# A change to a kernel

A Trainium2 kernel in raw Bass. Each change is traced through the code before it is run; then its result is given, and at the end why.

## The inputs

From the reference program:

~~~python
kernel_name = 'mk_seq_postln_d2_jaxref_r8_168c80'
~~~

The reference program's inputs, by name, type and shape:

~~~text
L0_attn_x: float32 [4, 512, 256]
L0_attn_wq: float32 [256, 256]
L0_attn_wk: float32 [256, 64]
L0_attn_wv: float32 [256, 64]
L0_attn_wo: float32 [256, 256]
L0_ffn_gate_w: float32 [256, 8]
L0_ffn_w1: float32 [8, 256, 128]
L0_ffn_b1: float32 [8, 128]
L0_ffn_w2: float32 [8, 128, 256]
L0_ffn_b2: float32 [8, 256]
L0_ffn_shared_w1: float32 [256, 256]
L0_ffn_shared_b1: float32 [256]
L0_ffn_shared_w2: float32 [256, 256]
L0_ffn_shared_b2: float32 [256]
L1_attn_Wq: float32 [256, 1536]
L1_attn_Wk: float32 [256, 1536]
L1_attn_Wv: float32 [256, 384]
L1_attn_Wb: float32 [256, 12]
L1_attn_Wa: float32 [256, 12]
L1_attn_Wg: float32 [256, 384]
L1_attn_Wo: float32 [384, 256]
L1_attn_conv_wq: float32 [1536, 4]
L1_attn_conv_wk: float32 [1536, 4]
L1_attn_conv_wv: float32 [384, 4]
L1_attn_A_log: float32 [12]
L1_attn_dt_bias: float32 [12]
L1_attn_norm_w: float32 [32]
L1_ffn_gate_w: float32 [16, 256]
L1_ffn_w_gate: float32 [16, 256, 176]
L1_ffn_w_up: float32 [16, 256, 176]
L1_ffn_w_down: float32 [16, 176, 256]
L1_ffn_sw_gate: float32 [256, 352]
L1_ffn_sw_up: float32 [256, 352]
L1_ffn_sw_down: float32 [352, 256]
~~~

## The kernel

This version passes the check below. Parts that the changes do not touch are left out, as marked.

~~~python
import numpy as np
from contextlib import ExitStack
import concourse.bass as bass
from concourse import mybir
F32 = mybir.dt.float32
BF16 = mybir.dt.bfloat16
ALU = mybir.AluOpType
ACT = mybir.ActivationFunctionType
AX = mybir.AxisListType
P = 128
BATCH, T, C = 4, 512, 256
NT = T // P
TILES = BATCH * NT
CK = C // P
EPS_LN = 1e-5
A_HEADS, A_KV, A_D, WINDOW = 16, 4, 16, 32
A_ROT = A_HEADS + A_KV
# ... lines 18 to 22 left out
NEG = -1.0e30
# ... lines 24 to 31 left out
    inv = (np.float32(1.0) / np.float32(10000.0) ** (np.arange(0, A_D, 2, dtype=np.float32) / np.float32(A_D))).astype(np.float32)
# ... lines 33 to 37 left out
    later = (w >= q // WINDOW * WINDOW) & (w <= q)
    first = np.where(q < WINDOW, w <= q, (w >= q // WINDOW * WINDOW - HALF) & (w <= q - HALF))
    later, first = (np.where(m, 0.0, NEG) for m in (later, first))
# ... lines 41 to 49 left out
def layer0_attention(nc, d):
    ctx, sems = ExitStack(), []
    with ctx:
        def sb(name, shape, dt=F32):
            return ctx.enter_context(nc.sbuf_tensor("a_" + name, shape, dt))
        def pb(name, shape, dt=F32):
            return ctx.enter_context(nc.psum_tensor("a_" + name, shape, dt))
        def sem(name):
            sems.append(nc.alloc_semaphore("a_" + name))
            return sems[-1]
        ident, identb = sb("ident", [P, P]), sb("identb", [P, P], BF16)
# ... lines 61 to 77 left out
        inv_z, scaled = sb("inv_z", [P, 2, NT, 4]), sb("scaled", [P, 2, NT, 4, A_D])
# ... lines 79 to 81 left out
        rstd, mhalf = sb("rstd", [P, NT]), sb("mhalf", [P, NT])
        TB = [pb(f"turn{n}", [P, T]) for n in range(2)]
        AB = [pb(f"acc{n}", [P, 2, T]) for n in range(2)]
        CB = [pb(f"out{n}", [P, T]) for n in range(2)]
        TBh = [t[:].bitcast(BF16) for t in TB]
        loaded, x_in, x_turned, xT_ready = sem("loaded"), sem("x_in"), sem("x_turned"), sem("xT_ready")
        projected, split, chain, v_copied = sem("projected"), sem("split"), sem("chain"), sem("v_copied")
# ... lines 89 to 94 left out
        var_ready, rstd_ready, ln_done, stored, ones = sem("var_ready"), sem("rstd_ready"), sem("ln_done"), sem("stored"), sem("ones")
# ... lines 96 to 179 left out
                def weigh(h):
                    pe.wait_ge(expd, 2 * A_HEADS * b + 2 * h + 2)
                    if h % 4 == 0 and h:
                        pe.wait_ge(ot_ready, 2 * A_KV * b + h // 2)
                    p0, p1 = probs[:, h % 2, 0, :], probs[:, h % 2, 1, :]
                    past = [p1[:, 0:T], p1[:, T:T + 384], p0[:, T:T + 256], p0[:, T + 256:T + 384]]
                    rows = slice(32 * (h % 4), 32 * (h % 4) + 32)
                    for j in range(NT):
                        nc.tensor.matmul(CB[0][rows, j * P:T], v_tile[:, j, h // 4, :], past[j], start=j == 0, stop=j == NT - 1)
                    for i in range(NT):
                        last = nc.tensor.matmul(CB[1][rows, i * P:(i + 1) * P], v_win[:, i, h // 4, :], p0[:, i * P:(i + 1) * P],
                                                start=True, stop=True)
                    last.then_inc(pv_done, 1)
# ... lines 193 to 396 left out
def layer0_experts(nc, d):
    ctx, sems = ExitStack(), []
    with ctx:
        def sb(name, shape, dt=F32):
            return ctx.enter_context(nc.sbuf_tensor("f_" + name, shape, dt))
        def pb(name, shape, dt=F32):
            return ctx.enter_context(nc.psum_tensor("f_" + name, shape, dt))
        def sem(name):
            sems.append(nc.alloc_semaphore("f_" + name))
            return sems[-1]
        ident = sb("ident", [P, P])
# ... lines 408 to 419 left out
        rstd, mhalf = sb("rstd", [P, NT]), sb("mhalf", [P, NT])
        TB = [pb(f"turn{n}", [P, T]) for n in range(2)]
        HB = [pb(f"hid{n}", [P, T]) for n in range(2)]
        YB = [pb(f"sum{n}", [P, NT, C]) for n in range(2)]
        loaded, x_in, x_turned, xT_ready, consts = sem("loaded"), sem("x_in"), sem("x_turned"), sem("xT_ready"), sem("consts")
        routed, shifted, exped, gated, g_turned, gT_ready = (sem(n) for n in ("routed", "shifted", "exped", "gated", "g_turned", "gT_ready"))
        hidden, gelued, summed, added, chain = (sem(n) for n in ("hidden", "gelued", "summed", "added", "chain"))
        var_ready, rstd_ready, ln_done, stored = (sem(n) for n in ("var_ready", "rstd_ready", "ln_done", "stored"))
# ... lines 428 to 470 left out
                def project(u):
                    chunks = range(F_SH) if u == 0 else [u + F_SH - 1]
                    pe.wait_ge(gelued, F_UNITS * b + chunks[-1] + 1)
                    pe.wait_ge(added, F_SUMS * b + max(u - 1, 0))
                    for t in range(NT):
                        for n in chunks:
                            last = nc.tensor.matmul(YB[u % 2][:, t, :], h[:, n % 4, t * P:(t + 1) * P], w2[:, n, :],
                                                    start=n == chunks[0], stop=u > 0)
                        if u == 0:
                            last = nc.tensor.matmul(YB[0][:, t, :], gatesT[:, t * P:(t + 1) * P], b2[:], start=False, stop=True)
                    last.then_inc(summed, 1)
# ... lines 482 to 580 left out
D_H, D_K, D_V, TAPS = 12, 128, 32, 4
KDIM, VDIM = D_H * D_K, D_H * D_V
VC = VDIM // P
CH = NT
EPS_L2, EPS_RMS = 1e-6, 1e-5
BLK = 16
NB = P // BLK
H = P // 2
# ... lines 589 to 598 left out
def layer1_projections(nc, d):
    ctx, sems = ExitStack(), []
    with ctx:
        def sb(name, shape, dt=F32):
            return ctx.enter_context(nc.sbuf_tensor("p_" + name, shape, dt))
        def pb(name, shape, dt=F32):
            return ctx.enter_context(nc.psum_tensor("p_" + name, shape, dt))
        def sem(name):
            sems.append(nc.alloc_semaphore("p_" + name))
            return sems[-1]
        NG = VDIM + 2 * D_H
        ident = sb("ident", [P, P])
        upto, after, ones = sb("upto", [P, P]), sb("after", [P, P]), sb("ones", [P, P])
        w = sb("w", [P, CK, NG])
        x, xT, hT = sb("x", [P, NT, C]), sb("xT", [P, CK, T]), sb("hT", [P, CK, TILES * P])
# ... lines 614 to 616 left out
        beta, g = sb("beta", [P, D_H, TILES]), sb("g", [P, D_H, TILES])
# ... lines 618 to 620 left out
        conv, vT, v_tok = sb("conv", [P, 2, T]), sb("vT", [P, BATCH, T]), sb("v_tok", [P, TILES, P])
        TB = [pb(f"turn{n}", [P, T]) for n in range(2)]
        GB = [pb(f"gate{n}", [P, T]) for n in range(2)]
        VB = [pb(f"val{n}", [P, T]) for n in range(2)]
        loaded, x_in, x_turned, xT_ready, projected, silued, copied, gated, stored = (
            sem(n) for n in ("loaded", "x_in", "x_turned", "xT_ready", "projected", "silued", "copied", "gated", "stored"))
        chain, achain, summed, decayed, out = (sem(n) for n in ("chain", "achain", "summed", "decayed", "out"))
        w_in, v_proj, v_scaled, v_conv, v_silu, v_turned, v_out, v_stored, hT_ready = (
            sem(n) for n in ("w_in", "v_proj", "v_scaled", "v_conv", "v_silu", "v_turned", "v_out", "v_stored", "hT_ready"))
# ... lines 630 to 702 left out
        def _(act):
# ... lines 704 to 712 left out
            with act.Fori(0, VC) as m:
                act.wait_ge(w_in, 32 * m + 32)
                def silu(b):
                    act.wait_ge(v_conv, BATCH * m + b + 1)
                    nc.scalar.activation(vT[:, b, :], conv[:, b % 2, :], ACT.Silu).then_inc(v_silu, 1)
# ... lines 718 to 746 left out
        def _(dve):
# ... lines 748 to 759 left out
            with dve.Fori(0, VC) as m:
                dve.wait_ge(v_stored, 16 * m)
                for b in range(BATCH):
                    dve.wait_ge(v_scaled, BATCH * m + b + 1)
                    for j in range(1, TAPS):
                        dst = conv[:, b % 2, j:T]
# ... lines 766 to 791 left out
            for n in range(SERIES - 1, 0, -1):
                link(nc.vector.scalar_tensor_tensor(z[:], z[:], 1.0 / (2 * n + 1), q[:], ALU.add, ALU.mult))
            link(nc.vector.scalar_tensor_tensor(z[:], z[:], 1.0, s[:], ALU.add, ALU.mult))
            link(nc.vector.scalar_tensor_tensor(z[:], z[:], 2.0, acc[:], ALU.mult, ALU.add))
            link(nc.vector.tensor_scalar(z[:], z[:], -1.0, None, ALU.mult))
# ... lines 797 to 802 stand in the diff
        def sb(name, shape, dt=F32):
            return ctx.enter_context(nc.sbuf_tensor("d_" + name, shape, dt))
        def pb(name, shape, dt=F32):
            return ctx.enter_context(nc.psum_tensor("d_" + name, shape, dt))
        def sem(name):
            sems.append(nc.alloc_semaphore("d_" + name))
            return sems[-1]
        ident, identb = sb("ident", [P, P]), sb("identb", [P, P], BF16)
        upto, after, ones1 = sb("upto", [P, P]), sb("after", [P, P]), sb("ones1", [P, 1])
        past, pair = sb("past", [P, CH, P], BF16), sb("pair", [P, P])
        hT = sb("hT", [P, CK, TILES * P])
        decays = sb("decays", [P, 3, D_H, TILES])
        beta, g = sb("beta", [P, D_H, TILES]), sb("g", [P, D_H, TILES])
# ... lines 816 to 824 stand in the diff
        g_upto = sb("g_upto", [P, 2, CH, P])
        decay = sb("decay", [P, 2, CH, P])
        AT, qkT = sb("AT", [P, 2, TILES, P]), sb("qkT", [P, 2, TILES, P])
        blk, prod = sb("blk", [P, BLK, BLK]), sb("prod", [P, BLK, BLK])
# ... lines 829 to 855 stand in the diff
        v_d, gate_d, o_d = (d[n].rearrange("(t p) (h c) -> h p t c", p=P, c=D_V) for n in ("v", "gate", "o"))
        a_blk, u_blk, l_blk = d["a_blk"], d["u_blk"], d["l_blk"]
# ... lines 858 to 876 stand in the diff
            for dst, src in ((ident[:], d["c_ident"]), (identb[:], d["c_identb"]), (upto[:], d["c_upto"]), (after[:], d["c_after"]),
# ... lines 878 to 914 stand in the diff
                sp.wait_ge(inv_out, 32 * n + 32)
                for j in range(NB):
# ... lines 917 to 991 stand in the diff
                for b in range(BATCH):
                    pe.wait_ge(x1_e, BATCH * n + b + 1)
                    times(b, U16, X1).then_inc(u1, 1)
                for b in range(BATCH):
                    pe.wait_ge(u1_e, 2 * BATCH * n + b + 1)
                    times(b, X1, U16).then_inc(u1, 1)
# ... lines 998 to 1000 left out
                for b in range(BATCH):
                    pe.wait_ge(x2_e, BATCH * n + b + 1)
                    times(b, U, X2).then_inc(u2, 1)
                for b in range(BATCH):
                    pe.wait_ge(u2_e, 2 * BATCH * n + b + 1)
                    times(b, X2, U).then_inc(u2, 1)
                for b in range(BATCH):
# ... lines 1008 to 1014 stand in the diff
                    pe.sem_inc(carrier)
                    for c in range(CH):
# ... lines 1017 to 1034 stand in the diff
                            last = nc.tensor.matmul(LB[3][:, b, 0:D_V], k_tok[:, b * CH + c, :], eps[:, b, :], start=True, stop=True)
                        last.then_inc(added, 1)
# ... lines 1037 to 1069 stand in the diff
                        ins.then_inc(done, 1)
                q = [slice(32 * j, 32 * (j + 1)) for j in range(4)]
                lo, hi = slice(0, H), slice(H, P)
                rows = [slice(b * CH, (b + 1) * CH) for b in range(BATCH)]
# ... lines 1074 to 1080 left out
                for b in range(BATCH):
                    act.wait_ge(u2, 2 * BATCH * n + BATCH + b + 1)
                    cut(U[:, rows[b], :], LB[b], q[0], q[1])
                    cut(U[:, rows[b], :], LB[b], q[2], q[3], u2_e)
                for b in range(BATCH):
                    act.wait_ge(x3, BATCH * n + b + 1)
                    cut(X3[:, rows[b], :], LB[b], hi, lo, x3_e, sign=-1.0)
# ... lines 1088 to 1175 stand in the diff
                    left = blk[:, r, None, r + 1:BLK].broadcast_to([P, m, m])
                    right = inv[:, r + 1:BLK, r + 1:BLK].rearrange("p t c -> p c t")
                    nc.vector.tensor_tensor(prod[:, 0:m, 0:m], left, right, ALU.mult).then_inc(bchain, 1)
                    dve.wait_ge(bchain, (2 * BLK - 3) * n + 2 * m - 1)
                    ins = nc.vector.tensor_reduce(inv[:, r, r + 1:BLK], prod[:, 0:m, 0:m], AX.X, ALU.add, negate=True)
                    if r:
                        ins.then_inc(bchain, 1)
                        dve.wait_ge(bchain, (2 * BLK - 3) * n + 2 * m)
# ... lines 1184 to 1190 stand in the diff
                    dec = decays[:, 1, n, b * CH:(b + 1) * CH]
                    nc.vector.tensor_tensor(k_tok[:, rows[b], :], LB[b][:], dec[:, :, None].broadcast_to([P, CH, P]), ALU.mult).then_inc(k_ready, 1)
                for b in range(BATCH):
                    dve.wait_ge(x1, BATCH * n + b + 1)
                    nc.vector.tensor_tensor(X1[:, rows[b], :], LB[b][:], pair[:, None, :].broadcast_to([P, CH, P]), ALU.mult).then_inc(x1_e, 1)
                for b in range(BATCH):
                    dve.wait_ge(u1, 2 * BATCH * n + b + 1)
                    nc.vector.tensor_tensor(L[:, rows[b], :], LB[b][:], L16[:, rows[b], :], ALU.add).then_inc(u1_e, 1)
# ... lines 1199 to 1221 stand in the diff
                            dve.wait_ge(s_dec, (CH - 2) * n + c)
                            nc.vector.tensor_tensor(S[:], LB[3][:, :, 0:D_V], S_decayed[:], ALU.add).then_inc(s_ready, 1)
                        else:
                            nc.vector.tensor_copy(S[:], LB[3][:, :, 0:D_V]).then_inc(s_ready, 1)
                        dve.wait_ge(added, (2 * CH - 1) * n + 2 * c + 2)
                    else:
                        dve.wait_ge(added, (2 * CH - 1) * n + 2 * c + 1)
                    if c:
# ... lines 1230 to 1251 stand in the diff
M_C = -(-M_I // P)
M_CS = -(-M_IS // P)
SLOT = 6
# ... lines 1255 to 1269 left out
def layer1_output(nc, d):
    ctx, sems = ExitStack(), []
    with ctx:
        def sb(name, shape, dt=F32):
            return ctx.enter_context(nc.sbuf_tensor("m_" + name, shape, dt))
        def pb(name, shape, dt=F32):
            return ctx.enter_context(nc.psum_tensor("m_" + name, shape, dt))
        def sem(name):
            sems.append(nc.alloc_semaphore("m_" + name))
            return sems[-1]
        ident, before, ones = sb("ident", [P, P]), sb("before", [P, P], BF16), sb("ones", [P, P], BF16)
# ... lines 1281 to 1286 left out
        y, x3, x3T = sb("y", [P, NT, C]), sb("x3", [P, NT, C]), sb("x3T", [P, CK, T])
# ... lines 1288 to 1290 left out
        rstd, mhalf = sb("rstd", [P, NT]), sb("mhalf", [P, NT])
# ... lines 1292 to 1308 left out
        TB = [pb(f"turn{n}", [P, T]) for n in range(2)]
        GB = [pb(f"hid{n}", [P, T]) for n in range(4)]
# ... lines 1311 to 1323 left out
        w_in = [sem(f"e_w_in{s}") for s in range(2)]
# ... lines 1325 to 1332 left out
        def later(n, least=1):
            return not isinstance(n, int) or n >= least
# ... lines 1335 to 1379 left out
        def _(pe):
            pe.wait_ge(loaded, LOADED)
            pe.wait_ge(consts, 8)
            def project(b):
# ... lines 1384 to 1387 left out
                for k in range(VC):
                    bank = (TB[0], TB[1], GB[0])[k]
# ... lines 1390 to 1481 left out
            def project(b):
                act.wait_ge(o_turned, b + 1)
                for k in range(VC):
                    nc.scalar.activation(oT[:, k, :], (TB[0], TB[1], GB[0])[k][:], ACT.Copy).then_inc(oT_ready, 1)
# ... lines 1486 to 1746 left out
~~~

## The check

Each version is built for the chip and then run in the instruction-level simulator with its race detector on. The run must end, and the outputs must be finite and agree with the reference within bounds. A version can fail by a data race, a semaphore race, a deadlock, NaN or inf, wrong values, a read of memory that it has not written, or a refusal by the build. The simulator fills memory that was never written with NaN and refuses most reads of bytes that still belong to an earlier tile. The race detector takes semaphore waits and drains, with what follows from them, as order. Queue order serves between TensorE's matmuls and transposes, except in the row-tile case below; on another engine it does not order a compute instruction's write after an earlier compute instruction's read, whatever the distance. It also counts as data races, when nothing orders them, two engines on one PSUM bank and 32-partition quadrant, reads included; two matmuls from different row tiles of one tiling mode into one bank and quadrant; and two Pool instructions in which different Q7 cores both read or both write the same 16 partitions, the cores being counted from each operand's start partition. A wait on an engine's compute instruction covers its earlier compute instructions. Most reads of SBUF or PSUM bytes last written under another tensor's name are refused, padding included.

## Change 1, to the kernel above

~~~diff
--- before.py
+++ after.py
@@ -797,6 +797,7 @@
             nc.vector.tensor_tensor(g[:], z[:], decay_rate[:, :, None].broadcast_to([P, D_H, TILES]), ALU.mult).then_inc(g_ready, 1)
     nc.clear_and_free_semaphores(sems)
     nc.all_engine_barrier()
+KQ_BUFS = 3
 def layer1_delta_rule(nc, d):
     ctx, sems = ExitStack(), []
     with ctx:
@@ -816,9 +817,9 @@
         power = sb("power", [P, 2, TILES])
         w = sb("w", [P, 2, 2, CK, P])
         cw = sb("cw", [P, 2, 2, TAPS])
-        v_h, gate_h = sb("v_h", [P, 2, TILES, D_V]), sb("gate_h", [P, 2, TILES, D_V])
+        v_h, gate_h = sb("v_h", [P, 3, TILES, D_V]), sb("gate_h", [P, 3, TILES, D_V])
         conv = sb("conv", [P, 2, T])
-        kq = sb("kq", [P, 2, 2, BATCH, T])
+        kq = sb("kq", [P, KQ_BUFS, 2, BATCH, T])
         squares = sb("squares", [P, 2, 2, T])
         norm2, norm = sb("norm2", [P, 2, TILES]), sb("norm", [P, 2, 2, TILES])
         a = sb("a", [P, 2, TILES])
@@ -829,27 +830,30 @@
         inv, invT = sb("inv", [P, BLK, BLK]), sb("invT", [P, BLK, BLK])
         U16, L16 = sb("U16", [P, TILES, P]), sb("L16", [P, TILES, P])
         U, L = sb("U", [P, TILES, P]), sb("L", [P, TILES, P])
-        X1, X2, X3 = sb("X1", [P, TILES, P]), sb("X2", [P, TILES, P]), sb("X3", [P, TILES, P])
+        X1, X2 = sb("X1", [P, TILES, P]), sb("X2", [P, TILES, P])
+        X3 = X1
         k_tok = sb("k_tok", [P, TILES, P])
         R = sb("R", [P, BATCH, D_V])
         S, S_decayed = sb("S", [P, BATCH, D_V]), sb("S_decayed", [P, BATCH, D_V])
         eps, from_S = sb("eps", [P, BATCH, D_V]), sb("from_S", [P, BATCH, D_V])
-        o, o2 = sb("o", [P, TILES, D_V]), sb("o2", [P, TILES, D_V])
+        o = sb("o", [P, TILES, D_V])
         mean2 = sb("mean2", [P, TILES])
         mhalf = sb("mhalf", [P, TILES])
         o_out = sb("o_out", [P, TILES, D_V])
+        o2 = o_out
         PB = [pb(f"prep{n}", [P, T]) for n in range(2)]
         DB, NB_ = pb("dec", [P, T]), pb("nrm", [P, 2, TILES])
         LB = [pb(f"rec{n}", [P, CH, P]) for n in range(4)]
-        (loaded, consts, w_in, v_in, proj, scaled, conved, silued, squared, norms, n_ready, pow_ready, gu_ready,
+        (loaded, consts, proj, scaled, conved, silued, squared, norms, n_ready, pow_ready, gu_ready,
          diff, decayed, kk, attn, blk_out, blk_in, inverted, inv_out, inv_back, k_turned, k_ready, x1, x1_e, u1, u1_e, x2,
-         x2_e, u2, u2_e, x3, x3_e, u3, u3_e, from_s, r_ready, solved, eps_ready, added, s_ready, o_ready, s_dec, mean_ready,
-         rms_ready, o_done, stored, chain, bchain, rchain) = (sem(n) for n in (
-            "loaded", "consts", "w_in", "v_in", "proj", "scaled", "conved", "silued", "squared", "norms", "n_ready", "pow_ready",
+         x2_e, u2, u2_e, x3, x3_e, u3, u3_e, from_k, from_q, r_ready, solved, eps_ready, added, s_ready, o_ready, s_dec, mean_ready,
+         rms_ready, o_done, stored, cchain, nchain, bchain, rchain) = (sem(n) for n in (
+            "loaded", "consts", "proj", "scaled", "conved", "silued", "squared", "norms", "n_ready", "pow_ready",
             "gu_ready", "diff", "decayed", "kk", "attn", "blk_out", "blk_in", "inverted", "inv_out",
             "inv_back", "k_turned", "k_ready", "x1", "x1_e", "u1", "u1_e", "x2", "x2_e", "u2", "u2_e", "x3", "x3_e", "u3",
-            "u3_e", "from_s", "r_ready", "solved", "eps_ready", "added", "s_ready", "o_ready", "s_dec", "mean_ready",
-            "rms_ready", "o_done", "stored", "chain", "bchain", "rchain"))
+            "u3_e", "from_k", "from_q", "r_ready", "solved", "eps_ready", "added", "s_ready", "o_ready", "s_dec", "mean_ready",
+            "rms_ready", "o_done", "stored", "cchain", "nchain", "bchain", "rchain"))
+        w_in, v_in = [sem(f"w_in{n}") for n in range(2)], [sem(f"v_in{n}") for n in range(3)]
         carrier, sp_carrier = sem("carrier"), sem("sp_carrier")
         wkq = [d["L1_attn_Wk"].rearrange("(k p) (h c) -> h p k c", p=P, c=P), d["L1_attn_Wq"].rearrange("(k p) (h c) -> h p k c", p=P, c=P)]
         cwkq = [d["L1_attn_conv_wk"].rearrange("(h p) c -> h p c", p=P), d["L1_attn_conv_wq"].rearrange("(h p) c -> h p c", p=P)]
@@ -858,19 +862,6 @@
         by_b = lambda t, c: t.rearrange("p (b c) v -> p b c v", b=BATCH)[:, :, c, :]
         def decays_of(which, n, c):
             return decays[:, which, n, :].rearrange("p (b c) -> p b c", b=BATCH)[:, :, c:c + 1].broadcast_to([P, BATCH, D_V])
-        def later(n, least=1):
-            return not isinstance(n, int) or n >= least
-        def steps(eng, names):
-            prepare, recur, invert = names
-            prepare(0, 0)
-            invert(0, 0)
-            with eng.Fori(0, D_H // 2 - 1) as i:
-                for s in range(2):
-                    prepare(2 * i + s + 1, 1 - s)
-                    recur(2 * i + s, s, True)
-            prepare(D_H - 1, 1)
-            recur(D_H - 2, 0, True)
-            recur(D_H - 1, 1, False)
         block = ctx.enter_context(nc.Block())
         @block.sync
         def _(sp):
@@ -878,37 +869,30 @@
                              (past[:], d["c_past"]), (pair[:], d["c_pair"]), (hT[:], d["hT"]), (decays[:], d["decays"]),
                              (beta[:], d["beta"]), (g[:], d["g"])):
                 sp.dma_start(dst, src).then_inc(loaded, 16)
-            def load_weights(n, s):
-                if later(n, 2):
+            def load_weights(n):
+                if n >= 2:
                     sp.wait_ge(conved, 8 * n - 8)
                     sp.sem_inc(sp_carrier)
                 for i in range(2):
-                    sp.dma_start(w[:, s, i, :, :], wkq[i][n, :, :, :]).then_inc(w_in, 16)
-                    sp.dma_start(cw[:, s, i, :], cwkq[i][n, :, :]).then_inc(w_in, 16)
-            def prepare(n, s):
-                if later(n, 2):
-                    sp.wait_ge(o_done, n - 1)
+                    sp.dma_start(w[:, n % 2, i, :, :], wkq[i][n, :, :, :]).then_inc(w_in[n % 2], 16)
+                    sp.dma_start(cw[:, n % 2, i, :], cwkq[i][n, :, :]).then_inc(w_in[n % 2], 16)
+            def load_values(n):
+                if n >= 3:
+                    sp.wait_ge(o_done, n - 2)
                     sp.sem_inc(sp_carrier)
-                sp.dma_start(v_h[:, s, :, :], v_d[n, :, :, :]).then_inc(v_in, 16)
-                sp.dma_start(gate_h[:, s, :, :], gate_d[n, :, :, :]).then_inc(v_in, 16)
+                sp.dma_start(v_h[:, n % 3, :, :], v_d[n, :, :, :]).then_inc(v_in[n % 3], 16)
+                sp.dma_start(gate_h[:, n % 3, :, :], gate_d[n, :, :, :]).then_inc(v_in[n % 3], 16)
+            def spread_blocks(n):
                 sp.wait_ge(attn, 8 * n + 8)
                 for j in range(NB):
                     r = slice(BLK * j, BLK * (j + 1))
-                    sp.dma_start(a_blk[j, :, :, :].rearrange("c s t -> s c t"), AT[r, s, :, r]).then_inc(blk_out, 16)
+                    sp.dma_start(a_blk[j, :, :, :].rearrange("c s t -> s c t"), AT[r, n % 2, :, r]).then_inc(blk_out, 16)
                 sp.wait_ge(blk_out, 16 * NB * (n + 1))
                 sp.sem_inc(sp_carrier)
-                if later(n):
+                if n:
                     sp.wait_ge(inverted, 2 * n)
                 sp.dma_start(blk[:].rearrange("p s t -> p (s t)"), a_blk.rearrange("j c s t -> (j c) (s t)")).then_inc(blk_in, 16)
-                if not isinstance(n, int) or n < D_H - 1:
-                    load_weights(n + 1, 1 - s)
-            def recur(n, s, follow):
-                if follow:
-                    invert(n + 1, 1 - s)
-                sp.wait_ge(o_done, n + 1)
-                sp.sem_inc(sp_carrier)
-                sp.dma_start(o_d[n, :, :, :], o_out[:]).then_inc(stored, 16)
-            def invert(n, s):
+            def gather_blocks(n):
                 sp.wait_ge(inverted, 2 * n + 2)
                 sp.dma_start(u_blk.rearrange("j c s t -> (j c) (s t)"), inv[:].rearrange("p s t -> p (s t)")).then_inc(inv_out, 16)
                 sp.dma_start(l_blk.rearrange("j c s t -> (j c) (s t)"), invT[:].rearrange("p s t -> p (s t)")).then_inc(inv_out, 16)
@@ -917,75 +901,89 @@
                     r = slice(BLK * j, BLK * (j + 1))
                     sp.dma_start(U16[r, :, r], u_blk[j, :, :, :].rearrange("c s t -> s c t")).then_inc(inv_back, 16)
                     sp.dma_start(L16[r, :, r], l_blk[j, :, :, :].rearrange("c s t -> s c t")).then_inc(inv_back, 16)
-            load_weights(0, 0)
-            steps(sp, (prepare, recur, invert))
+            def store(n):
+                sp.wait_ge(o_done, n + 1)
+                sp.sem_inc(sp_carrier)
+                sp.dma_start(o_d[n, :, :, :], o_out[:]).then_inc(stored, 16)
+            load_weights(0)
+            load_weights(1)
+            for n in range(3):
+                load_values(n)
+            spread_blocks(0)
+            gather_blocks(0)
+            load_weights(2)
+            spread_blocks(1)
+            for n in range(D_H):
+                if n + 3 < D_H:
+                    load_weights(n + 3)
+                if n + 1 < D_H:
+                    gather_blocks(n + 1)
+                store(n)
+                if n + 3 < D_H:
+                    load_values(n + 3)
+                if n + 2 < D_H:
+                    spread_blocks(n + 2)
             sp.wait_ge(stored, 16 * D_H)
         @block.tensor
         def _(pe):
             pe.wait_ge(loaded, 160)
-            pe.wait_ge(consts, 9)
-            def prepare(n, s):
-                pe.wait_ge(w_in, 64 * n + 64)
-                def sum_squares(b):
-                    if b == 0 and later(n):
-                        pe.wait_ge(n_ready, n)
-                    pe.wait_ge(squared, BATCH * n + b + 1)
-                    for i in range(2):
-                        for c in range(CH):
-                            last = nc.tensor.matmul(NB_[:, i, b * CH + c:b * CH + c + 1], squares[:, b % 2, i, c * P:(c + 1) * P], ones1[:],
-                                                    start=True, stop=True)
-                    last.then_inc(norms, 1)
+            pe.wait_ge(consts, 8)
+            def project(n, f):
+                b, i = f // 2, f % 2
+                if f == 0:
+                    pe.wait_ge(w_in[n % 2], 64 * (n // 2) + 64)
+                if f >= 2:
+                    pe.wait_ge(conved, 8 * n + f - 1)
+                elif n:
+                    pe.wait_ge(attn, 8 * n)
+                for k in range(CK):
+                    last = nc.tensor.matmul(PB[f % 2][:], w[:, n % 2, i, k, :], hT[:, k, b * T:(b + 1) * T], start=k == 0, stop=k == CK - 1)
+                last.then_inc(proj, 1)
+            def sum_squares(n, b):
+                if b == 0 and n:
+                    pe.wait_ge(n_ready, n)
+                pe.wait_ge(squared, BATCH * n + b + 1)
+                for i in range(2):
+                    for c in range(CH):
+                        last = nc.tensor.matmul(NB_[:, i, b * CH + c:b * CH + c + 1], squares[:, b % 2, i, c * P:(c + 1) * P], ones1[:],
+                                                start=True, stop=True)
+                last.then_inc(norms, 1)
+            def form(n):
+                sum_squares(n, 2)
+                sum_squares(n, 3)
                 for f in range(8):
-                    b, i = f // 2, f % 2
-                    if f >= 2:
-                        pe.wait_ge(conved, 8 * n + f - 1)
-                    elif later(n):
-                        pe.wait_ge(attn, 8 * n)
-                    for k in range(CK):
-                        last = nc.tensor.matmul(PB[f % 2][:], w[:, s, i, k, :], hT[:, k, b * T:(b + 1) * T], start=k == 0, stop=k == CK - 1)
-                    last.then_inc(proj, 1)
-                    if f in (5, 7):
-                        sum_squares(f // 2 - 2)
-                def differences(b):
-                    pe.wait_ge(gu_ready, BATCH * n + b + 1)
-                    if b or later(n):
-                        pe.wait_ge(decayed, BATCH * n + b)
-                    nc.tensor.matmul(DB[:], after[:], g_upto[:, b % 2, :, :].rearrange("p c t -> p (c t)"), start=True, stop=False)
-                    nc.tensor.matmul(DB[:], identb[:], past[:].rearrange("p c t -> p (c t)"), start=False, stop=True).then_inc(diff, 1)
-                def products(f):
                     b, c2 = f // 2, f % 2
+                    if c2 == 0:
+                        pe.wait_ge(gu_ready, BATCH * n + b + 1)
+                        if b or n:
+                            pe.wait_ge(decayed, BATCH * n + b)
+                        if b == 0 and 2 <= n:
+                            pe.wait_ge(o_ready, CH * (n - 1))
+                        nc.tensor.matmul(DB[:], after[:], g_upto[:, b % 2, :, :].rearrange("p c t -> p (c t)"), start=True, stop=False)
+                        nc.tensor.matmul(DB[:], identb[:], past[:].rearrange("p c t -> p (c t)"), start=False, stop=True).then_inc(diff, 1)
                     if f < 2:
                         pe.wait_ge(conved, 8 * n + 8)
-                        pe.wait_ge(silued, 8 * n + 2)
+                        pe.wait_ge(silued, 8 * n + 8)
                     else:
                         pe.wait_ge(attn, 8 * n + f - 1)
                     for c in range(2):
                         t0 = (2 * c2 + c) * P
-                        last = nc.tensor.matmul(PB[f % 2][:, 2 * c * P:2 * (c + 1) * P], kq[:, s, 0, b, t0:t0 + P], kq[:, s, :, b, t0:t0 + P],
-                                                start=True, stop=True)
+                        last = nc.tensor.matmul(PB[f % 2][:, 2 * c * P:2 * (c + 1) * P], kq[:, n % KQ_BUFS, 0, b, t0:t0 + P],
+                                                kq[:, n % KQ_BUFS, :, b, t0:t0 + P], start=True, stop=True)
                     last.then_inc(kk, 1)
-                differences(0)
-                products(0)
-                products(1)
-                sum_squares(2)
-                sum_squares(3)
-                for b in range(1, BATCH):
-                    differences(b)
-                    products(2 * b)
-                    products(2 * b + 1)
-            def recur(n, s, follow):
-                if later(n):
+            def times(b, left, right):
+                for c in range(CH):
+                    last = nc.tensor.matmul(LB[b][:, c, :], left[:, b * CH + c, :], right[:, b * CH + c, :], start=True, stop=True)
+                return last
+            def invert(n):
+                if n:
                     pe.wait_ge(o_ready, CH * n)
                 for b in range(BATCH):
                     for c in range(CH):
-                        last = nc.tensor.transpose(LB[b][:, c, :], kq[:, s, 0, b, c * P:(c + 1) * P], ident[:])
+                        last = nc.tensor.transpose(LB[b][:, c, :], kq[:, n % KQ_BUFS, 0, b, c * P:(c + 1) * P], ident[:])
                     last.then_inc(k_turned, 1)
                 pe.wait_ge(inv_back, 16 * 2 * NB * (n + 1))
-                def times(b, left, right):
-                    for c in range(CH):
-                        last = nc.tensor.matmul(LB[b][:, c, :], left[:, b * CH + c, :], right[:, b * CH + c, :], start=True, stop=True)
-                    return last
-                A = AT[:, s, :, :]
+                A = AT[:, n % 2, :, :]
                 for b in range(BATCH):
                     pe.wait_ge(k_ready, BATCH * n + b + 1)
                     times(b, A, L16).then_inc(x1, 1)
@@ -1008,7 +1006,7 @@
                     pe.wait_ge(u2_e, 2 * BATCH * n + BATCH + b + 1)
                     pe.sem_inc(carrier)
                     for c in range(CH):
-                        last = nc.tensor.matmul(LB[b][H:P, c, 0:H], AT[0:H, s, b * CH + c, H:P], L[0:H, b * CH + c, 0:H], start=True, stop=True)
+                        last = nc.tensor.matmul(LB[b][H:P, c, 0:H], AT[0:H, n % 2, b * CH + c, H:P], L[0:H, b * CH + c, 0:H], start=True, stop=True)
                     last.then_inc(x3, 1)
                 for b in range(BATCH):
                     pe.wait_ge(x3_e, BATCH * n + b + 1)
@@ -1017,18 +1015,29 @@
                         last = nc.tensor.matmul(LB[b][0:H, c, H:P], X3[H:P, b * CH + c, 0:H], U[H:P, b * CH + c, H:P], start=True, stop=True)
                     last.then_inc(u3, 1)
                 pe.wait_ge(u3_e, BATCH * (n + 1))
+            def recur(n):
+                ahead = n + 2 < D_H
                 for c in range(CH):
                     if c:
                         pe.wait_ge(s_ready, (CH - 1) * n + c)
                         for b in range(BATCH):
-                            for i in range(2):
-                                last = nc.tensor.matmul(LB[0][:, b, i * D_V:(i + 1) * D_V], kq[:, s, i, b, c * P:(c + 1) * P], S[:, b, :],
-                                                        start=True, stop=True)
-                        last.then_inc(from_s, 1)
+                            last = nc.tensor.matmul(LB[0][:, b, 0:D_V], kq[:, n % KQ_BUFS, 0, b, c * P:(c + 1) * P], S[:, b, :], start=True, stop=True)
+                        last.then_inc(from_k, 1)
+                        if c == 1:
+                            pe.wait_ge(decayed, BATCH * min(n + 2, D_H))
+                        for b in range(BATCH):
+                            last = nc.tensor.matmul(DB[:, b * P:b * P + D_V], kq[:, n % KQ_BUFS, 1, b, c * P:(c + 1) * P], S[:, b, :], start=True, stop=True)
+                        last.then_inc(from_q, 1)
+                    if ahead:
+                        project(n + 2, 2 * c)
                     pe.wait_ge(r_ready, CH * n + c + 1)
                     for b in range(BATCH):
                         last = nc.tensor.matmul(LB[1][:, b, 0:D_V], U[:, b * CH + c, :], R[:, b, :], start=True, stop=True)
                     last.then_inc(solved, 1)
+                    if ahead:
+                        project(n + 2, 2 * c + 1)
+                        if c >= 2:
+                            sum_squares(n + 2, c - 2)
                     pe.wait_ge(eps_ready, CH * n + c + 1)
                     if c < CH - 1:
                         for b in range(BATCH):
@@ -1037,33 +1046,46 @@
                     if c:
                         pe.wait_ge(o_ready, CH * n + c)
                     for b in range(BATCH):
-                        last = nc.tensor.matmul(LB[2][:, b, 0:D_V], qkT[:, s, b * CH + c, :], eps[:, b, :], start=True, stop=True)
+                        last = nc.tensor.matmul(LB[2][:, b, 0:D_V], qkT[:, n % 2, b * CH + c, :], eps[:, b, :], start=True, stop=True)
                     last.then_inc(added, 1)
-            steps(pe, (prepare, recur, lambda n, s: None))
+            for n in range(2):
+                for f in range(8):
+                    project(n, f)
+                    if f in (5, 7):
+                        sum_squares(n, f // 2 - 2)
+                form(n)
+            for n in range(D_H):
+                invert(n)
+                recur(n)
+                if n + 2 < D_H:
+                    form(n + 2)
         @block.scalar
         def _(act):
             act.wait_ge(loaded, 160)
-            act.wait_ge(consts, 9)
-            def prepare(n, s):
-                act.wait_ge(w_in, 64 * n + 64)
-                def silu(f):
-                    b, i = f // 2, f % 2
-                    act.wait_ge(conved, 8 * n + f + 1)
-                    nc.scalar.activation(kq[:, s, i, b, :], conv[:, f % 2, :], ACT.Silu).then_inc(silued, 1)
+            act.wait_ge(consts, 8)
+            def silu(n, f):
+                b, i = f // 2, f % 2
+                act.wait_ge(conved, 8 * n + f + 1)
+                nc.scalar.activation(kq[:, n % KQ_BUFS, i, b, :], conv[:, f % 2, :], ACT.Silu).then_inc(silued, 1)
+            def convolve(n):
+                act.wait_ge(w_in[n % 2], 64 * (n // 2) + 64)
+                if n >= KQ_BUFS:
+                    act.wait_ge(o_ready, CH * (n - 2))
                 for f in range(8):
                     act.wait_ge(proj, 8 * n + f + 1)
                     if f >= 2:
-                        silu(f - 2)
+                        silu(n, f - 2)
                         act.wait_ge(silued, 8 * n + f - 1)
-                    nc.scalar.activation(conv[:, f % 2, :], PB[f % 2][:], ACT.Copy, scale=cw[:, s, f % 2, TAPS - 1:TAPS]).then_inc(scaled, 1)
-                silu(6)
-                silu(7)
+                    nc.scalar.activation(conv[:, f % 2, :], PB[f % 2][:], ACT.Copy, scale=cw[:, n % 2, f % 2, TAPS - 1:TAPS]).then_inc(scaled, 1)
+                silu(n, 6)
+                silu(n, 7)
+            def decays_up(n):
                 for b in range(BATCH):
                     act.wait_ge(diff, BATCH * n + b + 1)
                     if b >= 2:
                         act.wait_ge(attn, 8 * n + 2 * b - 2)
                     nc.scalar.activation(decay[:, b % 2, :, :], DB[:].rearrange("p (c t) -> p c t", c=CH), ACT.Exp).then_inc(decayed, 1)
-            def recur(n, s, follow):
+            def invert(n):
                 def cut(dst, src, r, c, done=None, sign=1.0):
                     ins = nc.scalar.activation(dst[r, :, c], src[r, :, c], ACT.Copy, scale=sign)
                     if done:
@@ -1088,88 +1110,117 @@
                 for b in range(BATCH):
                     act.wait_ge(u3, BATCH * n + b + 1)
                     cut(U[:, rows[b], :], LB[b], lo, hi, u3_e)
-            steps(act, (prepare, recur, lambda n, s: None))
+            for n in range(2):
+                convolve(n)
+                decays_up(n)
+            for n in range(D_H):
+                invert(n)
+                if n + 2 < D_H:
+                    convolve(n + 2)
+                    decays_up(n + 2)
         @block.gpsimd
         def _(pool):
-            for m, value in ((U16, 0.0), (L16, 0.0), (X2, 0.0), (X3, 0.0), (inv, 0.0), (ones1, 1.0), (mhalf, -0.5)):
+            for m, value in ((U16, 0.0), (L16, 0.0), (X2, 0.0), (inv, 0.0), (ones1, 1.0), (mhalf, -0.5)):
                 nc.gpsimd.memset(m[:], value).then_inc(consts, 1)
             nc.gpsimd.memset(power[:, 0, :], 0.5)
             nc.gpsimd.memset(power[:, 1, :], -0.5).then_inc(consts, 1)
-            pool.wait_ge(consts, 8)
+            pool.wait_ge(consts, 7)
             nc.gpsimd.affine_select(out=inv[:], in_=inv[:], compare_op=ALU.not_equal, fill=1.0, base=0,
                                     pattern=[[1, BLK], [-1, BLK]], channel_multiplier=0).then_inc(consts, 1)
             pool.wait_ge(loaded, 160)
             def spread(n, b):
+                if b >= 2:
+                    pool.wait_ge(diff, BATCH * n + b - 1)
+                elif n:
+                    pool.wait_ge(diff, BATCH * n - BATCH + b + 3)
                 nc.gpsimd.tensor_tensor(g_upto[:, b % 2, :, :], upto[:, None, :].broadcast_to([P, CH, P]),
                                         g[:, n, b * CH:(b + 1) * CH, None].broadcast_to([P, CH, P]), ALU.mult).then_inc(gu_ready, 1)
-            def prepare(n, s):
-                for b in range(2):
-                    if later(n):
-                        pool.wait_ge(diff, BATCH * n - BATCH + b + 3)
-                    spread(n, b)
-                for b in range(BATCH):
-                    pool.wait_ge(silued, 8 * n + 2 * b + 2)
-                    if b >= 2:
-                        pool.wait_ge(norms, BATCH * n + b - 1)
-                    elif later(n):
-                        pool.wait_ge(norms, BATCH * n - BATCH + b + 3)
-                    src = kq[:, s, :, b, :]
-                    nc.gpsimd.tensor_tensor(squares[:, b % 2, :, :], src, src, ALU.mult).then_inc(squared, 1)
+            def square(n, b):
+                pool.wait_ge(silued, 8 * n + 2 * b + 2)
+                if b >= 2:
+                    pool.wait_ge(norms, BATCH * n + b - 1)
+                elif n:
+                    pool.wait_ge(norms, BATCH * n - BATCH + b + 3)
+                src = kq[:, n % KQ_BUFS, :, b, :]
+                nc.gpsimd.tensor_tensor(squares[:, b % 2, :, :], src, src, ALU.mult).then_inc(squared, 1)
+            def raise_norms(n):
                 pool.wait_ge(n_ready, n + 1)
-                nc.gpsimd.tensor_tensor(norm[:, s, :, :], norm2[:], power[:], ALU.pow).then_inc(pow_ready, 1)
-                for b in range(2, BATCH):
-                    pool.wait_ge(diff, BATCH * n + b - 1)
-                    spread(n, b)
-            def recur(n, s, follow):
-                for c in range(1, CH):
-                    if c < CH - 1:
-                        pool.wait_ge(s_ready, (CH - 1) * n + c)
-                        nc.gpsimd.tensor_tensor(S_decayed[:], S[:], decays_of(2, n, c), ALU.mult).then_inc(s_dec, 1)
+                nc.gpsimd.tensor_tensor(norm[:, n % 2, :, :], norm2[:], power[:], ALU.pow).then_inc(pow_ready, 1)
+            def decay_state(n, c):
+                pool.wait_ge(s_ready, (CH - 1) * n + c)
+                nc.gpsimd.tensor_tensor(S_decayed[:], S[:], decays_of(2, n, c), ALU.mult).then_inc(s_dec, 1)
+            def raise_means(n):
                 pool.wait_ge(mean_ready, n + 1)
                 nc.gpsimd.tensor_tensor(mean2[:], mean2[:], mhalf[:], ALU.pow).then_inc(rms_ready, 1)
-            steps(pool, (prepare, recur, lambda n, s: None))
+            for n in range(2):
+                spread(n, 0)
+                spread(n, 1)
+                for b in range(BATCH):
+                    square(n, b)
+                raise_norms(n)
+                spread(n, 2)
+                spread(n, 3)
+            for n in range(D_H):
+                ahead = n + 2 < D_H
+                if ahead:
+                    spread(n + 2, 0)
+                    spread(n + 2, 1)
+                decay_state(n, 1)
+                if ahead:
+                    square(n + 2, 0)
+                decay_state(n, 2)
+                if ahead:
+                    square(n + 2, 1)
+                    square(n + 2, 2)
+                    square(n + 2, 3)
+                raise_means(n)
+                if ahead:
+                    raise_norms(n + 2)
+                    spread(n + 2, 2)
+                    spread(n + 2, 3)
         @block.vector
         def _(dve):
             dve.wait_ge(loaded, 160)
-            dve.wait_ge(consts, 9)
-            def prepare(n, s):
-                for f in range(8):
-                    dve.wait_ge(scaled, 8 * n + f + 1)
-                    for j in range(1, TAPS):
-                        dst = conv[:, f % 2, j:T]
-                        ins = nc.vector.scalar_tensor_tensor(dst, PB[f % 2][:, 0:T - j], cw[:, s, f % 2, TAPS - 1 - j:TAPS - j], dst, ALU.mult, ALU.add)
-                        if j < TAPS - 1:
-                            ins.then_inc(chain, 1)
-                            dve.wait_ge(chain, 19 * n + 2 * f + j)
-                    ins.then_inc(conved, 1)
+            dve.wait_ge(consts, 8)
+            def convolve(n, f):
+                dve.wait_ge(scaled, 8 * n + f + 1)
+                for j in range(1, TAPS):
+                    dst = conv[:, f % 2, j:T]
+                    ins = nc.vector.scalar_tensor_tensor(dst, PB[f % 2][:, 0:T - j], cw[:, n % 2, f % 2, TAPS - 1 - j:TAPS - j], dst, ALU.mult, ALU.add)
+                    if j < TAPS - 1:
+                        ins.then_inc(cchain, 1)
+                        dve.wait_ge(cchain, 2 * (8 * n + f) + j)
+                ins.then_inc(conved, 1)
+            def scales(n):
                 dve.wait_ge(norms, BATCH * (n + 1))
-                if later(n):
+                if n:
                     dve.wait_ge(pow_ready, n)
                 nc.vector.tensor_scalar(norm2[:], NB_[:], EPS_L2, None, ALU.add).then_inc(n_ready, 1)
                 dve.wait_ge(n_ready, n + 1)
-                nc.vector.reciprocal(a[:, s, :], norm2[:, 0, :]).then_inc(chain, 1)
-                dve.wait_ge(chain, 19 * n + 17)
-                nc.vector.tensor_tensor(a[:, s, :], a[:, s, :], beta[:, n, :], ALU.mult).then_inc(chain, 1)
-                dve.wait_ge(chain, 19 * n + 18)
-                for f in range(8):
-                    b, c2 = f // 2, f % 2
-                    if c2 == 0:
-                        dve.wait_ge(decayed, BATCH * n + b + 1)
-                    dve.wait_ge(kk, 8 * n + f + 1)
-                    bank = PB[f % 2][:].rearrange("p (c i t) -> p c i t", c=2, i=2)
-                    for c in range(2):
-                        t = b * CH + 2 * c2 + c
-                        nc.vector.scalar_tensor_tensor(AT[:, s, t, :], bank[:, c, 0, :], a[:, s, t:t + 1], decay[:, b % 2, 2 * c2 + c, :], ALU.mult, ALU.mult)
-                    t = b * CH + 2 * c2
-                    nc.vector.tensor_tensor(qkT[:, s, t:t + 2, :], bank[:, :, 1, :], decay[:, b % 2, 2 * c2:2 * c2 + 2, :], ALU.mult).then_inc(attn, 1)
+                nc.vector.reciprocal(a[:, n % 2, :], norm2[:, 0, :]).then_inc(nchain, 1)
+                dve.wait_ge(nchain, 3 * n + 1)
+                nc.vector.tensor_tensor(a[:, n % 2, :], a[:, n % 2, :], beta[:, n, :], ALU.mult).then_inc(nchain, 1)
+                dve.wait_ge(nchain, 3 * n + 2)
+            def weigh(n, f):
+                b, c2 = f // 2, f % 2
+                if c2 == 0:
+                    dve.wait_ge(decayed, BATCH * n + b + 1)
+                dve.wait_ge(kk, 8 * n + f + 1)
+                bank = PB[f % 2][:].rearrange("p (c i t) -> p c i t", c=2, i=2)
+                for c in range(2):
+                    t = b * CH + 2 * c2 + c
+                    nc.vector.scalar_tensor_tensor(AT[:, n % 2, t, :], bank[:, c, 0, :], a[:, n % 2, t:t + 1], decay[:, b % 2, 2 * c2 + c, :], ALU.mult, ALU.mult)
+                t = b * CH + 2 * c2
+                nc.vector.tensor_tensor(qkT[:, n % 2, t:t + 2, :], bank[:, :, 1, :], decay[:, b % 2, 2 * c2:2 * c2 + 2, :], ALU.mult).then_inc(attn, 1)
+            def scale_values(n):
                 dve.wait_ge(pow_ready, n + 1)
-                dve.wait_ge(v_in, 32 * n + 32)
-                nc.vector.tensor_tensor(v_h[:, s, :, :], v_h[:, s, :, :], norm[:, s, 0, :, None].broadcast_to([P, TILES, D_V]), ALU.mult)\
-                    .then_inc(chain, 1)
-                dve.wait_ge(chain, 19 * n + 19)
+                dve.wait_ge(v_in[n % 3], 32 * (n // 3) + 32)
+                nc.vector.tensor_tensor(v_h[:, n % 3, :, :], v_h[:, n % 3, :, :], norm[:, n % 2, 0, :, None].broadcast_to([P, TILES, D_V]), ALU.mult)\
+                    .then_inc(nchain, 1)
+                dve.wait_ge(nchain, 3 * n + 3)
             def invert_rows(n):
                 dve.wait_ge(blk_in, 16 * n + 16)
-                if later(n):
+                if n:
                     dve.wait_ge(inv_out, 32 * n)
                 for m in range(1, BLK):
                     r = BLK - 1 - m
@@ -1184,7 +1235,7 @@
                 ins.then_inc(inverted, 1)
                 dve.wait_ge(inverted, 2 * n + 1)
                 nc.vector.tensor_copy(invT[:].rearrange("p t s -> p s t"), inv[:]).then_inc(inverted, 1)
-            def recur(n, s, follow):
+            def evacuate(n):
                 rows = [slice(b * CH, (b + 1) * CH) for b in range(BATCH)]
                 for b in range(BATCH):
                     dve.wait_ge(k_turned, BATCH * n + b + 1)
@@ -1199,23 +1250,28 @@
                 for b in range(BATCH):
                     dve.wait_ge(u1, 2 * BATCH * n + BATCH + b + 1)
                     nc.vector.tensor_tensor(U[:, rows[b], :], LB[b][:], U16[:, rows[b], :], ALU.add).then_inc(u1_e, 1)
-                base = 7 * n
-                if follow:
-                    invert_rows(n + 1)
+            def recur(n):
+                ahead = n + 2 < D_H
+                base = 3 * n + 4 * n
                 for c in range(CH):
-                    r_src = by_b(v_h[:, s, :, :], c)
+                    r_src = by_b(v_h[:, n % 3, :, :], c)
                     if c:
-                        dve.wait_ge(o_ready, CH * n + c)
-                        dve.wait_ge(from_s, (CH - 1) * n + c)
-                        nc.vector.tensor_tensor(from_S[:], LB[0][:, :, D_V:2 * D_V], decays_of(0, n, c), ALU.mult)
+                        dve.wait_ge(from_k, (CH - 1) * n + c)
                         nc.vector.tensor_tensor(R[:], LB[0][:, :, 0:D_V], decays_of(0, n, c), ALU.mult).then_inc(rchain, 1)
                         dve.wait_ge(rchain, base + c)
                         nc.vector.tensor_tensor(R[:], r_src, R[:], ALU.subtract).then_inc(r_ready, 1)
+                        dve.wait_ge(o_ready, CH * n + c)
+                        dve.wait_ge(from_q, (CH - 1) * n + c)
+                        nc.vector.tensor_tensor(from_S[:], DB[:].rearrange("p (b t) -> p b t", b=BATCH)[:, :, 0:D_V], decays_of(0, n, c), ALU.mult)
+                        if ahead:
+                            convolve(n + 2, 2 * c - 1)
                     else:
                         nc.vector.tensor_copy(R[:], r_src).then_inc(r_ready, 1)
                     dve.wait_ge(solved, CH * n + c + 1)
-                    nc.vector.tensor_tensor(eps[:], LB[1][:, :, 0:D_V], a[:, s, :].rearrange("p (b c) -> p b c", b=BATCH)[:, :, c:c + 1]
+                    nc.vector.tensor_tensor(eps[:], LB[1][:, :, 0:D_V], a[:, n % 2, :].rearrange("p (b c) -> p b c", b=BATCH)[:, :, c:c + 1]
                                             .broadcast_to([P, BATCH, D_V]), ALU.mult).then_inc(eps_ready, 1)
+                    if ahead:
+                        convolve(n + 2, 2 * c)
                     if c < CH - 1:
                         dve.wait_ge(added, (2 * CH - 1) * n + 2 * c + 1)
                         if c:
@@ -1230,22 +1286,47 @@
                         nc.vector.tensor_tensor(by_b(o[:], c), LB[2][:, :, 0:D_V], from_S[:], ALU.add).then_inc(o_ready, 1)
                     else:
                         nc.vector.tensor_copy(by_b(o[:], c), LB[2][:, :, 0:D_V]).then_inc(o_ready, 1)
+                if ahead:
+                    convolve(n + 2, 7)
                 dve.wait_ge(o_ready, CH * n + CH)
                 vec = lambda t: t[:, :, None].broadcast_to([P, TILES, D_V])
-                nc.vector.tensor_tensor(o[:], o[:], vec(norm[:, s, 1, :]), ALU.mult).then_inc(rchain, 1)
+                nc.vector.tensor_tensor(o[:], o[:], vec(norm[:, n % 2, 1, :]), ALU.mult).then_inc(rchain, 1)
                 dve.wait_ge(rchain, base + 4)
+                if n:
+                    dve.wait_ge(stored, 16 * n)
                 nc.vector.tensor_tensor(o2[:], o[:], o[:], ALU.mult).then_inc(rchain, 1)
                 dve.wait_ge(rchain, base + 5)
                 nc.vector.tensor_reduce(mean2[:], o2[:], AX.X, ALU.add).then_inc(rchain, 1)
                 dve.wait_ge(rchain, base + 6)
                 nc.vector.tensor_scalar(mean2[:], mean2[:], 1.0 / D_V, EPS_RMS, ALU.mult, ALU.add).then_inc(mean_ready, 1)
-                nc.vector.tensor_tensor(o[:], o[:], gate_h[:, s, :, :], ALU.mult).then_inc(rchain, 1)
+                nc.vector.tensor_tensor(o[:], o[:], gate_h[:, n % 3, :, :], ALU.mult).then_inc(rchain, 1)
                 dve.wait_ge(rchain, base + 7)
+            def finish(n):
                 dve.wait_ge(rms_ready, n + 1)
-                if later(n):
-                    dve.wait_ge(stored, 16 * n)
-                nc.vector.tensor_tensor(o_out[:], o[:], vec(mean2), ALU.mult).then_inc(o_done, 1)
-            steps(dve, (prepare, recur, lambda n, s: invert_rows(n)))
+                nc.vector.tensor_tensor(o_out[:], o[:], mean2[:, :, None].broadcast_to([P, TILES, D_V]), ALU.mult).then_inc(o_done, 1)
+            for n in range(2):
+                for f in range(8):
+                    convolve(n, f)
+                scales(n)
+                for f in range(8):
+                    weigh(n, f)
+                scale_values(n)
+                if n == 0:
+                    invert_rows(0)
+            for n in range(D_H):
+                evacuate(n)
+                if n + 1 < D_H:
+                    invert_rows(n + 1)
+                recur(n)
+                if n + 2 < D_H:
+                    scales(n + 2)
+                    for f in range(8):
+                        weigh(n + 2, f)
+                        if f == 3:
+                            finish(n)
+                    scale_values(n + 2)
+                else:
+                    finish(n)
     nc.clear_and_free_semaphores(sems)
     nc.all_engine_barrier()
 M_E, M_TOP, M_I, M_IS, CAP = 16, 4, 176, 352, 128
~~~

### Trace

1. Hunks in order.
 - `KQ_BUFS = 3`; `kq` goes to three slots, `v_h` and `gate_h` to three.
 - `X3 = X1`, `o2 = o_out`. `from_s` splits into `from_k`/`from_q`, `chain` into `cchain`/`nchain`, and `w_in`/`v_in` become one semaphore per slot.
 - `steps` and `later` go. All engines are unrolled over 12 heads, with head n+2 prepared inside `recur(n)`.
 - SP: new order of loads, spreads, gathers, stores.
 - PE: `project`, `sum_squares`, `form`, `invert`, `recur`; q·S now lands in `DB`.
 - ACT: `convolve`, `decays_up`, `invert`.
 - Pool: no X3 memset, consts total 8, interleaved order.
 - DVE: `evacuate`, `recur`, `finish`, interleaved `convolve`.

2. Does SBUF still fit? Bytes per partition:
 - ident to pair 3332; hT 16384; decays, beta and g 3840; power, w and cw 4288: 27844.
 - v_h and gate_h 12288, conv 4096, kq 49152, squares 8192: 101572.
 - norm2, norm and a 512; g_upto and decay 8192; AT and qkT 32768; blk, prod, inv and invT 4096: 147140.
 - U16, L16, U, L, X1, X2 and k_tok 57344: 204484. R, S, S_decayed, eps and from_S 2560; o and o_out 4096; mean2 and mhalf 128: 211268.

 The Trainium skill gives about 208 KiB usable, 212992. It fits with about 1.7 KB over, and small alignment padding does not consume that. PSUM stays at eight banks.

3. Consts: six memsets, power, then `affine_select` make 8. Pool waits 7 before the select, and PE, ACT and DVE wait 8. These agree.

4. Does `X3 = X1` lose zeros or race? PE reads only `X3[H:P, .., 0:H]`, exactly what `cut(X3, .., hi, lo, x3_e)` writes. PE's reads of X1 precede the x3 matmuls, and ACT waits on `x3`. The next X1 write by DVE waits on `x1` of head n+1, which PE issues after reading X3 for head n and after waiting on `x3_e`. Closed.

5. `o2 = o_out`: could the square overwrite a store in flight? `dve.wait_ge(stored, 16 * n)` now precedes the square. `finish` writes o_out after the reduce, whose rchain count base+6 was waited on. SP stores after `o_done`. Closed.

6. kq slot (n+2)%3 held head n-1. ACT waits `o_ready` at CH*n before convolving head n+2, and the last o_ready of head n-1 follows its PE reads. Pool's squares of that head were consumed long before, through `squared` and `norms`. Closed.

7. Does `DB` serve two users safely?
 - At c=1 PE waits `decayed` 4*min(n+2,12): 8 for n=0, 48 for n=10 and 11, so ACT has read every earlier difference.
 - DVE reads `DB` into from_S before its `s_ready` of that step, so the next `from_q` write is behind that read.
 - `form(n+2)` waits `o_ready` CH*(n+1), behind from_S at c=3.
 - Each q product is its own start/stop matmul, so cleared bits harm no open group.

 No collision remains.

8. from_S is written without an increment and read by a later DVE add. Is that a same-engine race? The following `eps` increments `eps_ready`; PE waits on it and then posts `added`, and DVE waits on `added` before the add. The wait on eps covers the earlier from_S write. Closed.

9. Deadlock, head 2 inside recur(0).
 - c=0: project 0 waits attn 16 and `w_in[0]` 128. `load_weights(2)` is issued before SP's loop and needs only conved 8. project 1 follows; DVE convolves f=0 after eps.
 - c=1: project 2 needs conved 17, done. DVE convolves f=1 before waiting on `solved`; project 3 needs conved 18, and ACT scaled f=1 from c=0.
 - c=2: project 4 needs 19 (f=2 at c=1), project 5 needs 20 (f=3). `sum_squares(2,0)` needs silued 18, which needs proj 20, posted at c=1.
 - c=3: projects 6 and 7 need 21 and 22; `sum_squares(2,1)` needs proj 22, from c=2. Pool's `square(2,1)` sits behind `decay_state(0,2)`, fed by s_ready 2.
 - After the loop: convolve 7, silu 7, squares 2 and 3, then raise_means(0). `form(2)` sums 2 and 3, scales runs, and Pool's raise_norms(2) releases spreads 2 and 3. finish(0) at f=3 needs rms_ready, which Pool reached earlier.

 No cycle.

10. SP at n=0: load_weights(3) waits conved 16, met in the prologue. gather_blocks(1) waits inverted 4, and invert_rows(1) precedes recur(0); its blk came from the pre-loop spread_blocks(1). store(0) waits finish(0), load_values(3) needs o_done 1, and spread_blocks(2) needs attn 24. At n=11 only the store remains. U16/L16 refills wait on inverted, behind evacuate(n)'s reads. No stall.

11. Prologue: DVE stops at invert_rows(0) on blk_in 16, which SP supplies from attn 8. gather_blocks(0) then runs, and load_weights(2) and spread_blocks(1) follow. PE's head 1 needs attn 8 only. Closed.

12. Counts: cchain 2*(8n+f)+j advances two per f. nchain takes 3 per head. rchain takes three plus four, matching base=7n. `v_in[n % 3]` reaches 32*(n//3)+32, and a refill waits for o_done of that slot's previous user. A w slot is refilled only after conved of its previous head. No mixed increments meet a wait.

13. ACT rewrites conv[0] for a new head after silu(6) read it: is that ordered? `form` now waits `silued` 8n+8 before its products. kk leads to attn 8(n+1), which project waits on, and ACT waits on proj. Closed.

14. Last heads: finish(10) reads o, then recur(11) writes it with no form between. evacuate(11)'s k_ready increments cover finish; PE waits on k_ready and posts x1, and DVE waits on x1. The mean2 rewrite is behind `stored` 176. AT, qkT, a and norm slots n%2 are rewritten after recur(n)'s final waits. Closed.

15. Lines 998 to 1000 and 1074 to 1080 are left out and decide nothing here. The riskiest new access is q·S in `DB`, closed by `pe.wait_ge(decayed, BATCH * min(n + 2, D_H))` and `pe.wait_ge(o_ready, CH * (n - 1))`. The tight SBUF total also fits. The forecast is a pass.

Verdict before the run: it passes the check (chance of passing: 86 in 100).

### Result

The version passed the check. It also gave the right result on a Trainium2 chip.

## Why change 1 passed

A near version failed with a semaphore race:

~~~text
SemaphoreRace: Activation (I-8122) waits for semaphore $102 d_w_in >= 64, which can be met by SP (I-3078) (incremented it to 16), SP (I-3079) (incremented it to 32), SP (I-3080) (incremented it to 48), SP (I-3081) (incremented it to 64) and also by SP (I-3082) (incremented it to 80), SP (I-3083) (incremented it to 96), SP (I-3084) (incremented it to 112), SP (I-3085) (incremented it to 128): on hardware the wait may pass after either.
~~~

From that version to this one:

~~~diff
--- before.py
+++ after.py
@@ -845,13 +845,14 @@
         DB, NB_ = pb("dec", [P, T]), pb("nrm", [P, 2, TILES])
         LB = [pb(f"rec{n}", [P, CH, P]) for n in range(4)]
-        (loaded, consts, w_in, v_in, proj, scaled, conved, silued, squared, norms, n_ready, pow_ready, gu_ready,
+        (loaded, consts, proj, scaled, conved, silued, squared, norms, n_ready, pow_ready, gu_ready,
          diff, decayed, kk, attn, blk_out, blk_in, inverted, inv_out, inv_back, k_turned, k_ready, x1, x1_e, u1, u1_e, x2,
          x2_e, u2, u2_e, x3, x3_e, u3, u3_e, from_k, from_q, r_ready, solved, eps_ready, added, s_ready, o_ready, s_dec, mean_ready,
          rms_ready, o_done, stored, cchain, nchain, bchain, rchain) = (sem(n) for n in (
-            "loaded", "consts", "w_in", "v_in", "proj", "scaled", "conved", "silued", "squared", "norms", "n_ready", "pow_ready",
+            "loaded", "consts", "proj", "scaled", "conved", "silued", "squared", "norms", "n_ready", "pow_ready",
             "gu_ready", "diff", "decayed", "kk", "attn", "blk_out", "blk_in", "inverted", "inv_out",
             "inv_back", "k_turned", "k_ready", "x1", "x1_e", "u1", "u1_e", "x2", "x2_e", "u2", "u2_e", "x3", "x3_e", "u3",
             "u3_e", "from_k", "from_q", "r_ready", "solved", "eps_ready", "added", "s_ready", "o_ready", "s_dec", "mean_ready",
             "rms_ready", "o_done", "stored", "cchain", "nchain", "bchain", "rchain"))
+        w_in, v_in = [sem(f"w_in{n}") for n in range(2)], [sem(f"v_in{n}") for n in range(3)]
         carrier, sp_carrier = sem("carrier"), sem("sp_carrier")
         wkq = [d["L1_attn_Wk"].rearrange("(k p) (h c) -> h p k c", p=P, c=P), d["L1_attn_Wq"].rearrange("(k p) (h c) -> h p k c", p=P, c=P)]
@@ -874,12 +875,12 @@
                     sp.sem_inc(sp_carrier)
                 for i in range(2):
-                    sp.dma_start(w[:, n % 2, i, :, :], wkq[i][n, :, :, :]).then_inc(w_in, 16)
-                    sp.dma_start(cw[:, n % 2, i, :], cwkq[i][n, :, :]).then_inc(w_in, 16)
+                    sp.dma_start(w[:, n % 2, i, :, :], wkq[i][n, :, :, :]).then_inc(w_in[n % 2], 16)
+                    sp.dma_start(cw[:, n % 2, i, :], cwkq[i][n, :, :]).then_inc(w_in[n % 2], 16)
             def load_values(n):
                 if n >= 3:
                     sp.wait_ge(o_done, n - 2)
                     sp.sem_inc(sp_carrier)
-                sp.dma_start(v_h[:, n % 3, :, :], v_d[n, :, :, :]).then_inc(v_in, 16)
-                sp.dma_start(gate_h[:, n % 3, :, :], gate_d[n, :, :, :]).then_inc(v_in, 16)
+                sp.dma_start(v_h[:, n % 3, :, :], v_d[n, :, :, :]).then_inc(v_in[n % 3], 16)
+                sp.dma_start(gate_h[:, n % 3, :, :], gate_d[n, :, :, :]).then_inc(v_in[n % 3], 16)
             def spread_blocks(n):
                 sp.wait_ge(attn, 8 * n + 8)
@@ -931,5 +932,5 @@
                 b, i = f // 2, f % 2
                 if f == 0:
-                    pe.wait_ge(w_in, 64 * n + 64)
+                    pe.wait_ge(w_in[n % 2], 64 * (n // 2) + 64)
                 if f >= 2:
                     pe.wait_ge(conved, 8 * n + f - 1)
@@ -1068,5 +1069,5 @@
                 nc.scalar.activation(kq[:, n % KQ_BUFS, i, b, :], conv[:, f % 2, :], ACT.Silu).then_inc(silued, 1)
             def convolve(n):
-                act.wait_ge(w_in, 64 * n + 64)
+                act.wait_ge(w_in[n % 2], 64 * (n // 2) + 64)
                 if n >= KQ_BUFS:
                     act.wait_ge(o_ready, CH * (n - 2))
@@ -1214,5 +1215,5 @@
             def scale_values(n):
                 dve.wait_ge(pow_ready, n + 1)
-                dve.wait_ge(v_in, 32 * n + 32)
+                dve.wait_ge(v_in[n % 3], 32 * (n // 3) + 32)
                 nc.vector.tensor_tensor(v_h[:, n % 3, :, :], v_h[:, n % 3, :, :], norm[:, n % 2, 0, :, None].broadcast_to([P, TILES, D_V]), ALU.mult)\
                     .then_inc(nchain, 1)
~~~

The place most easily broken is the weight prefetch. SP now calls `load_weights(0)` and `load_weights(1)` back to back, with no wait between them because the guard is `if n >= 2`. Eight DMAs are then in flight together.

In the near version all eight raised one `w_in`. The message shows it: ACT waits for 64, which the four DMAs counted 16 to 64 can meet, and also the four counted 80 to 128. The Trainium skill's DMA page gives the rule: a semaphore counts engine completions, so when DMAs in flight share one, a later DMA's early increments can fill an earlier one's count. Head 0 could then be projected from weights not yet landed.

Here `w_in[n % 2]` gives each slot its own semaphore, and the wait is `64 * (n // 2) + 64`. Slot 0 is next raised by `load_weights(2)`, behind `sp.wait_ge(conved, 8 * n - 8)`, that is `conved` 8. `conved` 8 follows ACT's and PE's waits for 64, so those waits are over.

`v_in` has the same shape: three `load_values` calls are issued together, and `v_in[n % 3]` separates them, with a refill behind `o_done`. The near version's message names only `w_in`; a `v_in` failure is not run.

The trace in hindsight. Step 12 decided it: per-slot `w_in` and `v_in`, with refills behind `conved` and `o_done`, so no mixed increments meet a wait. It gave this little room and did not name the two unguarded loads at the start; step 15 ranked the `DB` products as riskiest instead, whose lines also hold.

Step 9 is false at "`load_weights(2)` is issued before SP's loop and needs only conved 8": that wait is right, but the call also stands behind `gather_blocks(0)`, which needs `inverted` 2. DVE reaches that in the prologue, so nothing stalls. Step 11 is likewise false at "PE's head 1 needs attn 8 only": `project(1, 0)` also waits for `w_in[1]` 64, and `project(1, 2)` for `conved` 9, which DVE posts only after `invert_rows(0)`. SP's feeding of `blk_in` from `attn` 8 needs nothing of head 1, so this makes no cycle.

The result settles the space sum in step 2 and the `X3`, `o2` and `DB` sharing. Step 15 says the left-out lines decide nothing, without their text.

To carry over. When a change lets DMA loads for several slots be issued ahead without a wait between them, check that each slot in flight has its own semaphore, or that each wait counts every load in flight on a shared one, and that a refill's increments are ordered after the waits on that slot's earlier count or after the increments that those waits counted.
